# A change to a kernel

A Trainium2 kernel in raw Bass. Each change is traced through the code before it is run; then its result is given, and at the end why.

## The inputs

From the reference program:

~~~python
kernel_name = 'mk_prb_d2_jaxref_r8_4bf721'
~~~

The reference program's inputs, by name, type and shape:

~~~text
L0_attn_x: float32 [2, 1024, 512]
L0_attn_Wqkv: float32 [512, 384]
L0_attn_bqkv: float32 [384]
L0_attn_Wo: float32 [128, 512]
L0_attn_bo: float32 [512]
L0_ffn_W_res: float32 [16, 512]
L0_ffn_W_pre: float32 [4, 512]
L0_ffn_W_post: float32 [4, 512]
L0_ffn_H_res_base: float32 [4, 4]
L0_ffn_H_pre_base: float32 [4]
L0_ffn_H_post_base: float32 [4]
L0_ffn_gate: float32 [1]
L0_ffn_W_branch: float32 [128, 128]
L1_attn_Wq: float32 [4096, 512]
L1_attn_Wk_down: float32 [256, 512]
L1_attn_Wv_down: float32 [256, 512]
L1_attn_Wk_up: float32 [1024, 256]
L1_attn_Wv_up: float32 [1024, 256]
L1_attn_Wo: float32 [512, 4096]
L1_ffn_weight: float32 [512, 512]
L1_ffn_lora_A: float32 [8, 512, 16]
L1_ffn_lora_B: float32 [8, 16, 512]
L1_ffn_gw1: float32 [32, 512]
L1_ffn_gb1: float32 [32]
L1_ffn_ln_gamma: float32 [32]
L1_ffn_ln_beta: float32 [32]
L1_ffn_gw2: float32 [8, 32]
L1_ffn_gb2: float32 [8]
~~~

## The kernel

This version passes the check below. Parts that the changes do not touch are left out, as marked.

~~~python
from contextlib import ExitStack
import numpy as np
import concourse.bass as bass
from concourse import mybir
F32 = mybir.dt.float32
F32R = mybir.dt.float32r
BF16 = mybir.dt.bfloat16
ALU = mybir.AluOpType
ACT = mybir.ActivationFunctionType
AX = mybir.AxisListType
P = 128
B, S, HID = 2, 1024, 512
N = B * S
NT = N // P
TB = S // P
CH = HID // P
D = 128
LN_EPS = 1e-5
RMS_EPS = 1.1920929e-07
NS = 4
NZ = NS * NS
NLOG = NZ + 2 * NS
# ... lines 23 to 29 left out
LAT = D // 4
LATW = KV_HEADS * LAT
LC = LATW // P
KVW = KV_HEADS * D
EXP, TOPK, RANK = 8, 2, 16
GH = 4 * EXP
ALPHA = 1.0 / RANK
CAPACITY = int(3.0 * N / EXP)
# ... lines 38 to 40 left out
class Shared:
    def __init__(self, nc):
        self.nc, self.own, self.cleared = nc, [], []
    def semaphore(self, name):
        self.own.append(self.nc.alloc_semaphore(name))
# ... lines 46 to 53 left out
XT, WQ, WO, REST, SCALING, KEPT = 34, 66, 82, 98, 202, 204
def placed(nc, name, kb, shape, dt=F32):
    return nc.alloc_sbuf_tensor_at(name, shape, dt, offset=BASE + int(kb * 1024))
class Column:
    def __init__(self, nc, kb, end):
        self.nc, self.at, self.end = nc, kb, end
    def __call__(self, name, shape, dt=F32):
        kb = self.at
        bytes_ = (2 if dt == BF16 else 4) * int(np.prod(shape[1:]))
        self.at += -(-bytes_ // 32) * 32 / 1024
        assert self.at <= self.end, (name, self.at, self.end)
        return placed(self.nc, name, kb, shape, dt)
def mm3(pe, out, terms, start=True, stop=True):
    n = len(terms)
    for i, (wh, wl, xh, xl) in enumerate(terms):
        pe.matmul(out, wh, xh, start=start and i == 0, stop=False)
        pe.matmul(out, wh, xl, start=False, stop=False)
        last = pe.matmul(out, wl, xh, start=False, stop=stop and i == n - 1)
    return last
def f32(ap):
    return ap.bitcast(F32)
# ... lines 75 to 86 left out
def layer0_project(nc, a, m, bank):
    with ExitStack() as ctx:
        def sem(name):
            return m.semaphore(name)
# ... lines 91 to 97 left out
        sb = Column(nc, 196, SCALING)
# ... lines 99 to 108 left out
        xn, x1 = m.xn0, m.acc
# ... lines 110 to 112 left out
        st_done, mv_done, var_eps, rstd_ok, xn_ok = sem("a_st"), sem("a_mv"), sem("a_var"), sem("a_rstd"), sem("a_xn")
        square, rms_ok, bo_ok = sem("a_square"), sem("a_rms"), sem("a_bo")
        wl_hi, wl_lo, wq_hi, wq_lo = sem("a_wlhi"), sem("a_wllo"), sem("a_wqhi"), sem("a_wqlo")
        xT_mm, xT_hi, xT_lo = sem("a_xTmm"), sem("a_xThi"), sem("a_xTlo")
# ... lines 117 to 121 left out
        TQ = 4
# ... lines 123 to 144 left out
        def _(pool):
# ... lines 146 to 152 left out
            def rstd_of(n):
                cols = slice(TQ * n, TQ * n + TQ)
# ... lines 155 to 158 left out
            def rms_of(half):
                cols = slice(TB * half, TB * half + TB)
# ... lines 161 to 195 left out
        def _(dve):
            done = 0
            def after(ins):
                nonlocal done
                done += 1
                ins.then_inc(head_done, 1)
                dve.wait_ge(head_done, done)
# ... lines 203 to 213 left out
            def norm(t):
                if t % TQ == 0:
                    dve.wait_ge(rstd_ok, t // TQ + 1)
                    dve.wait_ge(mv_done, t + TQ)
                    if t == 3 * TQ:
                        dve.wait_ge(wq_lo, 1)
                dve.tensor_scalar(xn[:, t, :], x1[:, t, :], mv[:, t, 0:1], rstd[:, t:t + 1], ALU.subtract,
                                  ALU.mult).then_inc(xn_ok, 1)
            def low_xT(t):
                dve.wait_ge(xT_hi, t + 1)
                cols = slice(t * P, t * P + P)
                dve.tensor_tensor(xT0_l[:, :, cols], turn_bank(t)[:].rearrange("p (c t) -> p c t", c=CH),
                                  f32(xT0_h[:, :, cols]), ALU.subtract).then_inc(xT_lo, 1)
# ... lines 227 to 274 left out
        def _(act):
# ... lines 276 to 281 left out
            def high_xT(*tiles):
                for t in tiles:
                    act.wait_ge(xT_mm, t + 1)
                    act.activation(xT0_h[:, :, t * P:t * P + P], turn_bank(t)[:].rearrange("p (c t) -> p c t", c=CH),
                                   ACT.Copy).then_inc(xT_hi, 1)
# ... lines 287 to 343 left out
        def _(pe):
            pe.wait_ge(const, 5)
            def turn_x(*tiles):
                for t in tiles:
                    pe.wait_ge(xn_ok, t + 1)
                    if t >= 4:
                        pe.wait_ge(xT_lo, t - 3 if t < 10 else t - 1)
                    for c in range(CH):
                        last = pe.transpose(turn_bank(t)[:, c * P:(c + 1) * P], xn[:, t, c * P:(c + 1) * P], m.ident[:])
                    last.then_inc(xT_mm, 1)
            def product(bk, wh, wl, out, n):
                cols = slice(512 * n, 512 * n + 512)
# ... lines 356 to 371 left out
            def turn_v(n):
# ... lines 373 to 375 left out
                for k in range(TQ):
                    last = pe.transpose(bank[6][:, k * D:k * D + D], vT[:, k * P:k * P + P], m.ident[:])
                last.then_inc(v_mm, 1)
            def turn_lg(n):
# ... lines 380 to 382 left out
                for k in range(TQ):
                    last = pe.transpose(log_place(n)[:, k * NLOG:(k + 1) * NLOG], lgT[:, k * P:k * P + P], m.ident[0:NLOG, 0:NLOG])
# ... lines 385 to 419 left out
def layer0_mix(nc, a, m, bank, bank2):
    with ExitStack() as ctx:
        def sem(name):
            return m.semaphore(name)
        sb = Column(nc, 196, SCALING)
        UQ = 4
# ... lines 426 to 428 left out
        sm, row, col, lrow, lcol = m.sk_sum, m.sk_row, m.sk_col, m.sk_lrow, m.sk_lcol
# ... lines 430 to 439 left out
        xn, x1 = m.xn0, m.acc
# ... lines 441 to 448 left out
        part_ok, part_mm, added = sem("b_part"), sem("b_partmm"), sem("b_added")
        RW_MAX, RW_DONE, GATE, LATER_HEAD = 2, 5, 8, 13
        TURNS, WEIGHS = ((0, 1, 2), (3, 4), (5, 6), (7,)), ((0,), (1, 2), (3, 4), (5, 6, 7))
        FIRST_MAX, PER_UNIT = 3, 17
        BY_ACT, SHARE_SLOTS = range(TB - 3, TB), UQ
        CHUNKS = (SINKHORN_ITERS - SINKHORN_CHUNK - EARLY_HALVES // 2, SINKHORN_CHUNK)
        block = ctx.enter_context(nc.Block())
        @block.sync
        def _(sp):
# ... lines 458 to 469 left out
        def _(pool):
# ... lines 471 to 481 left out
        def _(dve):
            done = 0
            def after(ins):
                nonlocal done
                done += 1
                ins.then_inc(chain, 1)
                dve.wait_ge(chain, done)
# ... lines 489 to 526 left out
            for t in range(NT):
                at = FIRST_MAX + PER_UNIT * (t // UQ)
# ... lines 529 to 562 left out
            mixes, at = 0, 2 * sum(CHUNKS)
# ... lines 564 to 586 left out
        def _(act):
# ... lines 588 to 601 left out
            def take_y(n):
                act.wait_ge(y_mm, n + 1)
                act.activation(y[:, UQ * n:UQ * n + UQ, :].rearrange("p t d -> p (t d)"), bank[1][:], ACT.Copy).then_inc(y_ok, 1)
            def logs():
                act.wait_ge(factors, 1)
                act.activation(lrow[:], row[:], ACT.Ln).then_inc(logs_ok, 1)
                act.activation(lcol[:], col[:], ACT.Ln).then_inc(logs_ok, 1)
                act.wait_ge(z_ok, 1)
                act.activation(K[:], Z[:], ACT.Exp).then_inc(k_ok, 1)
            for unit in range(UNITS + 1):
                for qt in range(UQ):
                    if unit:
                        if qt == 0:
                            take_y(unit - 1)
                        for j in TURNS[qt]:
# ... lines 617 to 620 left out
                            act.activation(pT[:, n % PT_SLOTS, :], bank[n % 2][:], ACT.Copy).then_inc(t_ok, 1)
# ... lines 622 to 632 left out
                if unit:
                    act.wait_ge(pv_mm, TB * unit)
                    act.activation(oT[:], bank[6][:], ACT.Copy).then_inc(o_ok, 1)
# ... lines 636 to 641 left out
                if unit == 2:
                    act.wait_ge(m.ffn_in, 16 * 5)
                    for high, low in m.right[0][:-1]:
                        act.activation(high[:], f32(low[:]), ACT.Copy).then_inc(m.ffn_hi, 1)
# ... lines 646 to 656 left out
            act.activation(high[:], f32(low[:]), ACT.Copy).then_inc(m.ffn_hi, 1)
        @block.tensor
        def _(pe):
            def branch_in(n):
# ... lines 661 to 663 left out
                for k in range(UQ):
                    for j in range(NS):
                        last = pe.matmul(bank[0][:, k * P:(k + 1) * P], shares[:, k, j, :], m.ident[:], start=j == 0, stop=j == NS - 1)
                last.then_inc(xp_mm, 1)
            def branch(n):
                pe.wait_ge(xpT_ok, n + 1)
                for k in range(UQ):
                    last = pe.matmul(bank[1][:, k * P:(k + 1) * P], y[:, UQ * n + k, :], wbr[:], start=True, stop=True)
                last.then_inc(y_mm, 1)
            for unit in range(UNITS + 1):
                b, bp = unit * UQ // TB, (unit - 1) * UQ // TB
                for qt in range(UQ):
                    if unit < UNITS:
# ... lines 677 to 679 left out
                        for half in range(2):
                            ks = slice(b * S + 512 * half, b * S + 512 * half + 512)
                            last = pe.matmul(bank[2 + 2 * (t % 2) + half][:], m.q0[:, t * P:t * P + P], m.k0[:, ks], start=True, stop=True)
                        last.then_inc(s_mm, 1)
# ... lines 684 to 718 left out
            for n, t in enumerate(BY_ACT):
                for j in range(NS + 1):
                    e = (NS + 1) * n + j
                    pe.wait_ge(part_ok, NS * (e + 1))
                    if j == 0:
                        pe.matmul(bank[2 + n][:], m.ones[0:1, :], bo[:], start=True, stop=False)
                    pe.matmul(bank[2 + n][:], m.ident[:], shares[:, e % SHARE_SLOTS, :, :].rearrange("p i d -> p (i d)"), start=False,
                              stop=j == NS).then_inc(part_mm, 1)
def layer1_inputs(nc, a, m, bank, b):
    with ExitStack() as ctx:
        def sem(name):
            return m.semaphore(f"c{b}_{name}")
        def at(name, kb, shape, dt=F32):
            return placed(nc, f"{name}{b}", kb, shape, dt)
        first, final = b == 0, b == B - 1
        TQ, HALVES = 4, 2
        x1 = m.acc[:, TB * b:TB * b + TB, :]
        xT_h, xT_l = m.xT[b][:, 0], m.xT[b][:, 1]
        RIGHT = m.right[b]
        (gw1_h, gw1_l), (la_h, la_l), (lb_h, lb_l), (wf_h, wf_l), (dn_h, dn_l) = RIGHT
        up_h, up_l = at("up_h", 98, [P, 2, LC, KVW], F32R), at("up_l", 114, [P, 2, LC, KVW], F32R)
        cmp_h, cmp_l = at("cmp_h", 130, [P, 2 * LC, S], F32R), at("cmp_l", 146, [P, 2 * LC, S], F32R)
        SLOTS = 4
        xn, st_kv = at("xn1", 162, [P, TB, HID]), at("kv_out", 162, [P, SLOTS, 2, 512], F32R)
        tmpT = at("tmpT", 190, [P, S])
        tmpT_first = at("tmpT_first", 178, [P, S])
        dn_parts = tuple(x[:].rearrange("p c (g k e) -> p c g k e", g=KV_HEADS, k=2) for x in (dn_h, dn_l))
# ... lines 746 to 762 stand in the diff
        w_in, const, w_lo, w_hi = sem("w_in"), sem("const"), sem("w_lo"), sem("w_hi")
        p_in = [sem(f"p_in{i}") for i in range(6)]
        parts_out = sem("parts_out")
        st_done, mv_done, var_eps, rstd_ok, xn_ok = sem("st"), sem("mv"), sem("var"), sem("rstd"), sem("xn")
        xT_mm, xT_hi, xT_lo = sem("xTmm"), sem("xThi"), sem("xTlo")
        h_mm, hT_ok, ht_mm, h_ok, lr_mm, lr_ok = (sem(n) for n in ("hmm", "hT", "htmm", "h", "lrmm", "lr"))
        main_mm, main_ok = sem("main"), sem("mainok")
        chain, hvar, hrstd, diff, ediff, cnt_mm = (sem(n) for n in ("chain", "hvar", "hrstd", "diff", "ediff", "cnt"))
        dn_mm, dn_hi, dn_ok = sem("dnmm"), sem("dnhi"), sem("dnok")
# ... lines 772 to 785 stand in the diff
            sp.dma_start(small[:], a["small1"]).then_inc(w_in, 16)
            if first:
                sp.dma_start(bo[:], a["small0"][:, 3 + NLOG:SMALL0]).then_inc(bo_in, 16)
                for kv in range(2):
                    sp.dma_start(f32(up_l[:, kv, :, :]), m.up_s[:, kv, :, :]).then_inc(p_in[kv], 16)
                sp.wait_ge(w_lo, 8)
                for k, (high, low) in enumerate(RIGHT):
                    sp.dma_start(m.parts[k][:, 0], f32(high[:])).then_inc(parts_out, 16)
                    sp.dma_start(m.parts[k][:, 1], f32(low[:])).then_inc(parts_out, 16)
                sp.wait_ge(w_lo, 16)
                for k, up in enumerate((up_h, up_l)):
                    sp.dma_start(m.up_parts[:, k], f32(up[:])).then_inc(parts_out, 16)
            else:
                for k in (3, 0, 1, 4, 2):
                    for j, part in enumerate(RIGHT[k]):
                        sp.dma_start(f32(part[:]), m.parts[k][:, j]).then_inc(p_in[k], 16)
                for k, up in enumerate((up_h, up_l)):
                    sp.dma_start(f32(up[:]), m.up_parts[:, k]).then_inc(p_in[5], 16)
            for w, (kind, i, n) in enumerate(ups):
                sp.wait_ge(kv_lo, w + 1)
                if kind == "k":
                    sp.dma_start(m.k_s[b * KV_HEADS + n, :, :, i * 512:i * 512 + 512], f32(st_kv[:, w % SLOTS])).then_inc(stored[w % SLOTS], 16)
                else:
                    dst = m.v_s[b, :, :, i, 4 * n:4 * n + 4, :].rearrange("p k g d -> p k (g d)")
# ... lines 810 to 826 stand in the diff
                sp.wait_ge(parts_out, 16 * 12)
                sp.wait_ge(spilled, 16)
        @block.gpsimd
        def _(pool):
            pool.memset(mhalf[:], -0.5).then_inc(const, 1)
            for e in range(EXP):
                pool.memset(rev[:, :, e:e + 1], float(EXP - e)).then_inc(const, 1)
            pool.wait_ge(const, 1 + EXP)
            def split_low(high, low):
                pool.tensor_tensor(low, f32(low), f32(high), ALU.subtract).then_inc(w_lo, 1)
            for n in range(HALVES):
                if first:
                    pool.wait_ge(m.ffn_hi, 5)
                    for c in (2 * n, 2 * n + 1):
                        split_low(wf_h[:, c], wf_l[:, c])
                cols = slice(TQ * n, TQ * n + TQ)
                pool.wait_ge(mv_done, TQ * (n + 1))
                pool.tensor_scalar(veps[:, cols], mv[:, cols, 1], 1.0, LN_EPS, ALU.mult, ALU.add).then_inc(var_eps, 1)
                pool.wait_ge(var_eps, n + 1)
                pool.tensor_tensor(rstd[:, cols], veps[:, cols], mhalf[:, cols], ALU.pow).then_inc(rstd_ok, 1)
            if first:
                for high, low in ((gw1_h, gw1_l), (la_h, la_l), (dn_h, dn_l), (lb_h, lb_l)):
                    split_low(high[:], low[:])
                for kv in range(2):
                    pool.wait_ge(p_in[kv], 16)
                    for c in range(LC):
                        for k in range(2):
                            ks = slice(512 * k, 512 * k + 512)
                            pool.tensor_tensor(up_h[:, kv, c, ks], f32(up_l[:, kv, c, ks]), m.zero[:].to_broadcast([P, 512]), ALU.add).then_inc(w_hi, 1)
                            pool.wait_ge(w_hi, 4 * kv + 2 * c + k + 1)
                            pool.tensor_tensor(up_l[:, kv, c, ks], f32(up_l[:, kv, c, ks]), f32(up_h[:, kv, c, ks]), ALU.subtract).then_inc(w_lo, 1)
                pool.wait_ge(bo_in, 16)
                for t in range(TB, NT):
                    pool.tensor_tensor(m.acc[:, t, :], m.acc[:, t, :], bo[:], ALU.add).then_inc(bo_ok, 1)
# ... lines 861 to 865 left out
        def latent_parts(d, bk):
            pr, n = downs[d]
            for half in range(2):
                for odd in range(2):
                    rows = slice(odd * 64, odd * 64 + 64)
                    cols = slice((2 * pr + half) * P + n * 64, (2 * pr + half) * P + n * 64 + 64)
                    src = bk[half * 64:half * 64 + 64, :].rearrange("p (t r q) -> p r q t", r=4, q=2)[:, :, odd, :]
                    yield cmp_h[rows, :, cols], cmp_l[rows, :, cols], src
        @block.vector
        def _(dve):
            def stats(n):
                for t in range(TQ * n, TQ * n + TQ):
                    dve.bn_stats(stat[:, t, :], x1[:, t, :]).then_inc(st_done, 1)
# ... lines 879 to 881 left out
            def norm(t):
                dve.wait_ge(rstd_ok, t // TQ + 1)
                dve.wait_ge(mv_done, t // TQ * TQ + TQ)
                dve.tensor_scalar(xn[:, t, :], x1[:, t, :], mv[:, t, 0:1], rstd[:, t:t + 1], ALU.subtract,
                                  ALU.mult).then_inc(xn_ok, 1)
            def low_xT(t):
                dve.wait_ge(xT_hi, t + 1)
# ... lines 889 to 898 stand in the diff
            def low_latent(d):
                dve.wait_ge(dn_hi, d + 1)
                for high, low, src in latent_parts(d, bank[DOWN_BANKS[d % 3]]):
                    last = dve.tensor_tensor(low, src, f32(high), ALU.subtract)
                last.then_inc(dn_ok, 1)
# ... lines 904 to 910 stand in the diff
                steps += 1
                ins.then_inc(chain, 1)
                dve.wait_ge(chain, steps)
            wide = lambda x: x.unsqueeze(2).to_broadcast([P, TB, GH])
            along = lambda x: x.unsqueeze(1).to_broadcast([P, TB, GH])
            bc = lambda x: x.unsqueeze(2).to_broadcast([P, TB, EXP])
            def gating():
                dve.wait_ge(h_ok, HALVES)
# ... lines 919 to 921 left out
                after(dve.tensor_tensor(h[:], h[:], wide(hstat[:, 0, :]), ALU.subtract))
# ... lines 923 to 942 left out
                for k in range(TOPK):
# ... lines 944 to 949 left out
                    after(dve.tensor_tensor(pick[:, :, k, :], score[:], bc(best[:]), ALU.is_equal))
                    if k + 1 < TOPK:
                        after(dve.scalar_tensor_tensor(out=gates[:], in0=pick[:, :, k, :], scalar=-1e38, in1=gates[:],
                                                       op0=ALU.mult, op1=ALU.add))
                    yield
                dve.tensor_tensor(best[:], top[:, 1, :], top[:, 0, :], ALU.subtract).then_inc(diff, 1)
                after(dve.tensor_reduce(m.counts[:, b], pick.rearrange("p t k e -> p (k e) t"), AX.X, ALU.add))
                if final:
                    dve.tensor_tensor(m.counts[:, 0], m.counts[:, 0], m.counts[:, 1], ALU.add).then_inc(diff, 1)
# ... lines 959 to 961 left out
                after(dve.tensor_scalar(tg[:, 0, :], tg[:, 1, :], 1.0, None, ALU.add))
                after(dve.reciprocal(tg[:, 0, :], tg[:, 0, :]))
                yield
                after(dve.tensor_tensor(tg[:, 1, :], tg[:, 1, :], tg[:, 0, :], ALU.mult))
                for k in range(TOPK):
                    after(dve.tensor_tensor(pick[:, :, k, :], pick[:, :, k, :], bc(tg[:, k, :]), ALU.mult))
# ... lines 968 to 1027 stand in the diff
                act.wait_ge(xT_mm, t + 1)
                act.activation(xT_h[:, :, t * P:t * P + P], bank[t % 2][:].rearrange("p (c t) -> p c t", c=CH),
                               ACT.Copy).then_inc(xT_hi, 1)
            def hidden(n):
                act.wait_ge(h_mm, n + 1)
                if n:
                    act.wait_ge(ht_mm, n)
                act.activation(hT[:], bank[2][0:GH, :], ACT.Identity, bias=gb1).then_inc(hT_ok, 1)
                act.wait_ge(lr_mm, n + 1)
                act.activation(tmpT[:, 512 * n:512 * n + 512], bank[3][:], ACT.Copy).then_inc(lr_ok, 1)
            def high_latent(d):
                act.wait_ge(dn_mm, d + 1)
# ... lines 1040 to 1071 stand in the diff
                pe.wait_ge(xn_ok, t + 1)
                if t >= 2:
                    pe.wait_ge(xT_lo, t - 1)
# ... lines 1075 to 1089 stand in the diff
                if n:
                    pe.wait_ge(hT_ok, n)
                    pe.wait_ge(lr_ok, n)
                elif first:
                    pe.wait_ge(w_lo, 6)
                else:
                    pe.wait_ge(p_in[0], 32)
                    pe.wait_ge(p_in[1], 32)
                for bk, (high, low), done in ((2, (gw1_h, gw1_l), h_mm), (3, (la_h, la_l), lr_mm)):
                    mm3(pe, bank[bk][:], [(high[:, c, :], low[:, c, :], xT_h[:, c, cols], xT_l[:, c, cols])
                                          for c in range(CH)]).then_inc(done, 1)
            def turn_h(n):
                pe.wait_ge(hT_ok, n + 1)
                if n:
                    pe.wait_ge(h_ok, n)
                for k in range(TQ):
                    last = pe.transpose(bank[7][:, k * GH:(k + 1) * GH], hT[:, k * P:(k + 1) * P], m.ident[0:GH, 0:GH])
                last.then_inc(ht_mm, 1)
            def down(d):
# ... lines 1109 to 1115 stand in the diff
                w = lambda x, c: x[:, c, 2 * pr:2 * pr + 2, :, :].rearrange("p g k e -> p (g k e)")
                x = lambda x, c: x[:, c, n * 512:n * 512 + 512]
                mm3(pe, bank[DOWN_BANKS[d % 3]][:], [(w(dn_parts[0], c), w(dn_parts[1], c), x(xT_h, c), x(xT_l, c))
                                                     for c in range(CH)]).then_inc(dn_mm, 1)
            def up(w):
                kind, i, n = ups[w]
                if w == 0:
                    pe.wait_ge(dn_ok, len(downs))
                    pe.wait_ge(lr_ok, HALVES)
# ... lines 1125 to 1132 stand in the diff
                    ks, ts = slice(n * D, n * D + D), slice(i * 512, i * 512 + 512)
                    terms = [(up_h[:, 0, c, ks], up_l[:, 0, c, ks], cmp_h[:, c, ts], cmp_l[:, c, ts]) for c in range(LC)]
                else:
                    if first and i == 0:
# ... lines 1137 to 1185 stand in the diff
            return m.semaphore(f"{name}{b}")
        HALF = S // 2
        ITERS = KV_HEADS
        named = Column(nc, REST, KEPT)
        def sb(name, shape, dt=F32):
            return named(f"{name}{b}", shape, dt)
        xT = m.xT[b]
        wq, wo, wq_in, wq_ok, wo_in = m.wq[b], m.wo[b], m.wq_in[b], m.wq_ok[b], m.wo_in[b]
        keys = sb("keys", [P, 2, S], F32R)
        vals = sb("vals", [P, 2, TB, D], F32R)
        q = sb("q", [P, 2, REP, S], F32R)
        probs = [sb("probs_even", [P, REP, S]), sb("probs_odd", [P, REP, S - P])]
        causal = sb("causal", [P, S], BF16)
        PT_SLOTS = 3
        pT = sb("pT", [P, PT_SLOTS, 2, REP * P], F32R)
        oT = sb("oT", [P, 2, 2, REP * P], F32R)
        free = sb("free", [P, 4])
        nmax, rsum, rinv = (sb(n, [P, TB, REP]) for n in ("nmax", "rsum", "rinv"))
# ... lines 1204 to 1239 left out
        def q_bank(k, first=False):
# ... lines 1241 to 1251 left out
        def steps(last):
# ... lines 1253 to 1294 left out
            for u in range(1, TB):
                n = TB - u + 1
                turns = [("turn", u - 1, k) for k in range(n)]
                rest = []
                for k in range(n):
                    rest += turns[k + LAG:k + LAG + 1] + [("weigh", u - 1, k)]
                first, second = len(rest) // 3, len(rest) * 2 // 3
# ... lines 1302 to 1352 left out
        def _(sp):
# ... lines 1354 to 1403 left out
        def _(pool):
# ... lines 1405 to 1469 left out
        def _(dve):
            def query_low(k, n, first=False):
                h, cols = q_place(k)
# ... lines 1473 to 1497 left out
            def body(it, last):
                for kind, *arg in steps(last):
# ... lines 1500 to 1506 left out
                    if kind == "max":
                        h = arg[1]
                        off, n, _ = columns(u)
# ... lines 1510 to 1547 left out
        def _(act):
            def query_high(k, n, first=False):
                h, cols = q_place(k)
                act.wait_ge(q_mm, n)
                act.activation(q[:, 0, h, cols], q_bank(k, first), ACT.Copy, scale=SCALE).then_inc(q_hi, 1)
            def body(it, last):
                for kind, *arg in steps(last):
                    u = arg[0]
                    if kind == "probs":
                        h = arg[1]
                        off, n, _ = columns(u)
# ... lines 1559 to 1569 left out
                    elif kind == "heads":
                        act.wait_ge(pv_mm, it * TILES + (PV0 + first_tile(u + 1)))
                        act.activation(oT[:, u % 2, 0, :], bank[O_BANK], ACT.Copy).then_inc(o_hi, 1)
# ... lines 1573 to 1588 left out
        def _(pe):
            def queries(k, chunks, first=False):
                h, cols = q_place(k)
# ... lines 1592 to 1594 left out
            def body(it, last):
                for kind, *arg in steps(last):
                    u = arg[0]
                    if kind == "scores":
# ... lines 1599 to 1609 left out
                        slot = bank2[2 * (h % 2)]
# ... lines 1611 to 1639 left out
                    elif kind == "project":
# ... lines 1641 to 1646 left out
                        mm3(pe, w_bank(u), [(oT[:, u % 2, 0, h * P:(h + 1) * P], oT[:, u % 2, 1, h * P:(h + 1) * P],
                                             wo[:, 0, h, :], wo[:, 1, h, :]) for h in range(REP)]).then_inc(w_mm, 1)
                    elif kind == "query":
# ... lines 1650 to 1653 left out
                        elif u >= REP:
                            if u == REP:
                                pe.wait_ge(wq_ok, it * CH + 2 * CH)
                            pe.wait_ge(x_add, it * TB + (X0 + int(u) - 1))
                        if u < QS - 1:
                            queries(u, range(CH)).then_inc(q_mm, 1)
                        elif u == QS - 1:
                            queries(u, range(1))
                        else:
                            queries(int(u), range(1, CH)).then_inc(q_mm, 1)
            pe.wait_ge(wq_ok, CH)
            for k in range(REP):
                queries(REP + k, range(CH), True).then_inc(q_mm, 1)
# ... lines 1667 to 1669 left out
def program(nc, a, out):
    with ExitStack() as ctx:
        psum = ctx.enter_context(nc.psum_tensor("psum", [P, 8 * 512], F32))
        bank = [psum[:, 512 * i:512 * i + 512] for i in range(8)]
        bank2 = [psum[:, 512 * i:512 * i + 1024] for i in range(7)]
        m = Shared(nc)
        m.acc = placed(nc, "acc", 0, [P, NT, HID])
        consts = Column(nc, 32, XT)
        m.ident, m.ones, m.zero = consts("ident", [P, P]), consts("ones", [P, P]), consts("zero", [P, 1])
# ... lines 1679 to 1684 left out
        m.pick, m.counts = kept("pick", [P, B, TB, TOPK, EXP]), kept("counts", [P, B, TOPK * EXP])
        m.allowed = kept("allowed", [P, TOPK, EXP])
# ... lines 1687 to 1691 left out
        m.wq_s, m.wo_s = internal("wq_copy", (KV_HEADS, P, CH, REP * D)), internal("wo_copy", (KV_HEADS, P, REP, HID))
# ... lines 1693 to 1696 left out
        m.parts = [internal("gw1_parts", (P, 2, CH, P)), internal("la_parts", (P, 2, CH, P)), internal("lb_parts", (P, 2, HID)),
                   internal("wf_parts", (P, 2, CH, HID)), internal("dn_parts", (P, 2, CH, HID))]
        m.up_parts = internal("up_parts", (P, 2, 2, LC, KVW))
        m.k_s = internal("k_parts", (B * KV_HEADS, P, 2, S))
        m.v_s = internal("v_parts", (B, P, 2, TB, KV_HEADS, D))
# ... lines 1702 to 1704 left out
        m.w_hi, m.wq_in, m.wq_ok, m.wo_in = ([ctx.enter_context(nc.semaphore(f"{n}{b}")) for b in range(B)]
                                             for n in ("w_hi", "wq_in", "wq_ok", "wo_in"))
        m.xn0 = placed(nc, "xn0", 98, [P, NT, HID])
        m.q0, m.k0, m.v0 = placed(nc, "q0", 130, [P, N]), placed(nc, "k0", 138, [P, N]), placed(nc, "v0", 146, [P, NT, D])
        m.logits = placed(nc, "logits", 194, [P, NT, NLOG])
        m.xT, m.wq, m.wo, m.right = [], [], [], []
        for b in range(B):
            m.xT.append(placed(nc, f"xT{b}", XT, [P, 2, CH, S], F32R))
            m.wq.append(placed(nc, f"wq{b}", WQ, [P, 2, CH, REP * D], F32R))
            m.wo.append(placed(nc, f"wo{b}", WO, [P, 2, REP, HID], F32R))
            places = ((178, "gw1", [P, CH, P]), (182, "la", [P, CH, P]), (186, "lb", [P, HID]), (WO, "wf", [P, CH, HID]),
# ... lines 1716 to 1724 stand in the diff
        m.end_stage()
        for b in range(B):
            layer1_inputs(nc, a, m, bank, b)
            m.end_stage()
            layer1_attention(nc, a, m, bank, bank2, out, b)
            if b < B - 1:
                m.end_stage()
def laid_out(x):
# ... lines 1733 to 1739 left out
    G = KV_HEADS
    base = np.concatenate([x["L0_ffn_H_res_base"].reshape(-1), x["L0_ffn_H_pre_base"], x["L0_ffn_H_post_base"]])
    w_log = np.concatenate([x["L0_ffn_W_res"], x["L0_ffn_W_pre"], x["L0_ffn_W_post"]]).T
    down = np.stack([x["L1_attn_Wk_down"], x["L1_attn_Wv_down"]]).reshape(2, G, LAT, HID).transpose(3, 1, 0, 2)
# ... lines 1744 to 1778 left out
~~~

## The check

Each version is built for the chip and then run in the instruction-level simulator with its race detector on. The run must end, and the outputs must be finite and agree with the reference within bounds. A version can fail by a data race, a semaphore race, a deadlock, NaN or inf, wrong values, a read of memory that it has not written, or a refusal by the build. The simulator fills memory that was never written with NaN and refuses most reads of bytes that still belong to an earlier tile.

## Change 1, to the kernel above

~~~diff
--- before.py
+++ after.py
@@ -746,17 +746,23 @@
         col = Column(nc, 194, KEPT)
         sb = lambda name, shape, dt=F32: col(f"{name}{b}", shape, dt)
         small = sb("small1", [P, SMALL1])
+        tw_h = [at(f"tw_h{i}_", 182 + 2 * i, [P, 512], F32R) for i in range(2)]
+        tw = [x[:, 512 * k:512 * k + 512] for x in (tmpT_first, tmpT) for k in range(2)]
+        if final:
+            wexp = sb("wexp", [P, TQ, EXP, RANK])
         gamma, beta = small[:, 0:GH], small[:, GH:2 * GH]
         gw2 = small[:, 2 * GH:2 * GH + EXP * GH].rearrange("p (e g) -> p e g", e=EXP)
         gb2, gb1 = small[:, SMALL1 - EXP - 1:SMALL1 - 1], small[0:GH, SMALL1 - 1:SMALL1]
         stat, mv = sb("st1", [P, TB, 6]), sb("mv1", [P, TB, 2])
         veps, rstd, mhalf = sb("veps1", [P, TB]), sb("rstd1", [P, TB]), sb("mhalf1", [P, TB])
+        h_at = col.at
         h, hs = sb("h", [P, TB, GH]), sb("hs", [P, TB, GH])
         hstat = sb("hstat", [P, 3, TB])
         gates, score, rev = sb("gates", [P, TB, EXP]), sb("score", [P, TB, EXP]), sb("rev", [P, TB, EXP])
         top, best, tg = sb("top", [P, TOPK, TB]), sb("best", [P, TB]), sb("tg", [P, TOPK, TB])
-        allowed = sb("allowed", [P, TOPK, EXP])
+        hT_at = col.at
         hT = sb("hT", [GH, 512])
+        tw_l = [at("tw_l_even", hT_at, [P, 512], F32R), at("tw_l_odd", h_at, [P, 512], F32R)]
         pick = m.pick[:, b]
         if first:
             bo, bo_in, bo_ok = sb("bo1", [P, HID]), sem("bo_in"), sem("bo_ok")
@@ -772,14 +778,21 @@
         kv_mm, kv_hi, kv_lo = sem("kvmm"), sem("kvhi"), sem("kvlo")
         stored = [sem(f"stored{i}") for i in range(SLOTS)]
         spilled, tmp_in = sem("spilled"), sem("tmp_in")
-        wx_ok, wx_mm, tw_ok, tw_hi, tw_lo, lora_mm, lora_ok = (
-            sem(n) for n in ("wx", "wxmm", "tw", "twhi", "twlo", "lora", "loraok"))
+        wx_ok, wx_mm, tw_ok, tw_hi, tw_lo = (sem(n) for n in ("wx", "wxmm", "tw", "twhi", "twlo"))
         downs = [(pr, n) for n in range(2) for pr in range(KV_HEADS // 2)]
         up_keys = [(n, hk) for n in range(2) for hk in range(KV_HEADS)]
         up_vals = [(j, n) for j in range(TB) for n in range(2)]
         ups = [("k", *u) for u in up_keys] + [("v", *u) for u in up_vals]
-        DOWN_BANKS, UP_BANKS, MAIN_BANKS = (6, 0, 1), (6, 0, 1, 2, 3, 7), (4, 5)
-        GATE_EXP = 18
+        DOWN_BANKS, MAIN_BANKS, SHARE_BANK = (6, 0, 1), (4, 5), 0
+        UP_BANKS = (6, 0, 1, 2, 3, 7) if first else (6, 1, 2, 3, 7)
+        UB = len(UP_BANKS)
+        GATE_EXP = 8 if first else 12
+        MAINS = TB if first else 6
+        SUMS = [("main", t) for t in range(MAINS)]
+        if final:
+            SUMS += [("lora", t) for t in range(TB + MAINS)] + [("both", t) for t in range(MAINS, TB)]
+        TOTAL = len(SUMS)
+        place_of = {what: p for p, what in enumerate(SUMS)}
         block = ctx.enter_context(nc.Block())
         @block.sync
         def _(sp):
@@ -810,17 +823,17 @@
                     sp.dma_start(dst, f32(st_kv[:, w % SLOTS])).then_inc(stored[w % SLOTS], 16)
                 if w == 8:
                     sp.wait_ge(dn_mm, len(downs))
-                    sp.wait_ge(main_mm, TB)
                     if first:
                         sp.wait_ge(parts_out, 16 * 12)
                     sp.dma_start(f32(m.wq[b][:, 1]), m.wq_s[0]).then_inc(m.wq_in[b], 16)
-                    sp.dma_start(f32(m.wo[b][:, 1]), m.wo_s[0]).then_inc(m.wo_in[b], 16)
                 if w == 2:
                     if first:
                         sp.wait_ge(lr_ok, HALVES)
                         sp.dma_start(m.tmp_s, tmpT[:]).then_inc(spilled, 16)
                     else:
                         sp.dma_start(tmpT_first[:], m.tmp_s).then_inc(tmp_in, 16)
+            sp.wait_ge(main_mm, TOTAL)
+            sp.dma_start(f32(m.wo[b][:, 1]), m.wo_s[0]).then_inc(m.wo_in[b], 16)
             for i in range(SLOTS):
                 sp.wait_ge(stored[i], 16 * len(range(i, len(ups), SLOTS)))
             if first:
@@ -889,10 +902,14 @@
                 cols = slice(t * P, t * P + P)
                 dve.tensor_tensor(xT_l[:, :, cols], bank[t % 2][:].rearrange("p (c t) -> p c t", c=CH),
                                   f32(xT_h[:, :, cols]), ALU.subtract).then_inc(xT_lo, 1)
-            def add_main(t):
-                dve.wait_ge(main_mm, t + 1)
-                dve.wait_ge(xn_ok, t + 1)
-                dve.tensor_tensor(x1[:, t, :], x1[:, t, :], bank[MAIN_BANKS[t % 2]][:], ALU.add).then_inc(main_ok, 1)
+            def add_sum(p):
+                kind, t = SUMS[p]
+                x = m.acc[:, t, :] if kind == "lora" else x1[:, t, :]
+                dve.wait_ge(main_mm, p + 1)
+                dve.wait_ge(xn_ok, t + 1 if kind != "lora" else TB)
+                if kind == "lora" and t >= TB:
+                    dve.wait_ge(main_ok, place_of["main", t - TB] + 1)
+                dve.tensor_tensor(x, x, bank[MAIN_BANKS[p % 2]][:], ALU.add).then_inc(main_ok, 1)
             def hidden(n):
                 dve.wait_ge(ht_mm, n + 1)
                 dve.tensor_copy(h[:, TQ * n:TQ * n + TQ, :], bank[7][:, 0:TQ * GH].rearrange("p (t g) -> p t g", t=TQ)).then_inc(h_ok, 1)
@@ -904,7 +921,7 @@
             def low_kv(w):
                 slot = w % SLOTS
                 dve.wait_ge(kv_hi, w + 1)
-                dve.tensor_tensor(st_kv[:, slot, 1, :], bank[UP_BANKS[w % 6]], f32(st_kv[:, slot, 0, :]), ALU.subtract).then_inc(kv_lo, 1)
+                dve.tensor_tensor(st_kv[:, slot, 1, :], bank[UP_BANKS[w % UB]], f32(st_kv[:, slot, 0, :]), ALU.subtract).then_inc(kv_lo, 1)
             steps = 0
             def after(ins):
                 nonlocal steps
@@ -968,60 +985,82 @@
                     yield
             stats(0)
             stats(1)
+            def weigh_picks(k):
+                weigh = m.allowed[:, k, :].unsqueeze(1).unsqueeze(1).to_broadcast([P, B, TB, EXP])
+                after(dve.tensor_tensor(m.pick[:, :, :, k, :], m.pick[:, :, :, k, :], weigh, ALU.mult))
+            def allow():
+                dve.wait_ge(cnt_mm, 1)
+                after(dve.tensor_scalar(m.allowed[:].rearrange("p k e -> p (k e)"), bank[MAIN_BANKS[0]][:, 0:TOPK * EXP], float(CAPACITY), ALPHA,
+                                        ALU.is_le, ALU.mult))
+                weigh_picks(0)
+            def join_picks():
+                weigh_picks(1)
+                dve.tensor_tensor(m.pick[:, :, :, 0, :], m.pick[:, :, :, 0, :], m.pick[:, :, :, 1, :], ALU.add).then_inc(diff, 1)
+            def weigh_low_rank(n):
+                dve.wait_ge(wx_mm, n + 1)
+                if n == 0:
+                    dve.wait_ge(tmp_in, 16)
+                if n == 2:
+                    dve.wait_ge(lr_ok, HALVES)
+                dve.tensor_tensor(tw[n], tw[n], bank[SHARE_BANK][:], ALU.mult).then_inc(tw_ok, 1)
+            def low_rank_low(n):
+                if n >= 2:
+                    dve.wait_ge(main_mm, place_of["lora", TQ * (n - 2) + TQ - 1] + 1)
+                dve.wait_ge(tw_hi, n + 1)
+                dve.tensor_tensor(tw_l[n % 2][:], tw[n], f32(tw_h[n % 2][:]), ALU.subtract).then_inc(tw_lo, 1)
             for t in range(TQ):
                 norm(t)
             low_xT(0)
             low_xT(1)
-            for t in range(TB):
-                if t + TQ < TB:
-                    norm(t + TQ)
-                if t + 2 < TB:
-                    low_xT(t + 2)
-                if t < 4:
-                    add_main(t)
-                if t == 6:
-                    hidden(0)
-            for d in range(len(downs)):
-                low_latent(d)
+            norm(4)
+            low_xT(2)
+            add_sum(0)
+            norm(5)
+            low_xT(3)
+            add_sum(1)
+            norm(6)
+            low_xT(4)
+            hidden(0)
+            norm(7)
+            low_xT(5)
+            add_sum(2)
+            low_xT(6)
+            add_sum(3)
+            low_xT(7)
+            low_latent(0)
+            low_latent(1)
             hidden(1)
             rest = gating()
-            for t in range(TQ, TB):
-                add_main(t)
+            next(rest)
+            for d in range(2, len(downs)):
+                low_latent(d)
                 next(rest)
+            for p in range(TQ, MAINS):
+                add_sum(p)
+                next(rest)
+                next(rest)
+            added = MAINS
             for w in range(len(ups)):
                 low_kv(w)
                 next(rest, None)
-            for _ in rest:
-                pass
+                if final:
+                    if w == 15:
+                        allow()
+                    if w == 16:
+                        join_picks()
+                    if w in (19, 22, 27, 30):
+                        weigh_low_rank((19, 22, 27, 30).index(w))
+                    if w in (21, 24, 29):
+                        low_rank_low((21, 24, 29).index(w))
+                    if w in (23, 25, 26, 28, 31):
+                        add_sum(added)
+                        added += 1
+            assert next(rest, None) is None
             if final:
-                weigh = lambda k: m.allowed[:, k, :].unsqueeze(1).unsqueeze(1).to_broadcast([P, B, TB, EXP])
-                dve.wait_ge(cnt_mm, 1)
-                after(dve.tensor_scalar(m.allowed[:].rearrange("p k e -> p (k e)"), bank[4][:, 0:TOPK * EXP], float(CAPACITY), ALPHA,
-                                        ALU.is_le, ALU.mult))
-                for k in range(TOPK):
-                    after(dve.tensor_tensor(m.pick[:, :, :, k, :], m.pick[:, :, :, k, :], weigh(k), ALU.mult))
-                after(dve.tensor_tensor(m.pick[:, :, :, 0, :], m.pick[:, :, :, 0, :], m.pick[:, :, :, 1, :], ALU.add))
-                for n in range(2 * HALVES):
-                    if n:
-                        dve.wait_ge(wx_mm, n)
-                    src = m.pick[:, n // 2, n % 2 * TQ:n % 2 * TQ + TQ, 0, :]
-                    dve.tensor_copy(m.wexp[:], src.unsqueeze(3).to_broadcast([P, TQ, EXP, RANK])).then_inc(wx_ok, 1)
-                    dve.wait_ge(wx_mm, n + 1)
-                    if n == 0:
-                        dve.wait_ge(tmp_in, 16)
-                    if n == 2:
-                        dve.wait_ge(lr_ok, HALVES)
-                    if n:
-                        dve.wait_ge(tw_lo, n)
-                    src = (tmpT_first, tmpT)[n // 2][:, n % 2 * 512:n % 2 * 512 + 512]
-                    dve.tensor_tensor(m.tw[:], src, bank[0][:], ALU.mult).then_inc(tw_ok, 1)
-                    dve.wait_ge(tw_hi, n + 1)
-                    dve.tensor_tensor(m.tw_l[:], m.tw[:], f32(m.tw_h[:]), ALU.subtract).then_inc(tw_lo, 1)
-                    for t in range(TQ * n, TQ * n + TQ):
-                        dve.wait_ge(lora_mm, t + 1)
-                        if t == 0:
-                            dve.wait_ge(main_ok, TB)
-                        dve.tensor_tensor(m.acc[:, t, :], m.acc[:, t, :], bank[MAIN_BANKS[t % 2]][:], ALU.add).then_inc(lora_ok, 1)
+                add_sum(added)
+                low_rank_low(3)
+                for p in range(added + 1, TOTAL):
+                    add_sum(p)
         @block.scalar
         def _(act):
             def high_xT(t):
@@ -1040,32 +1079,42 @@
                 for high, _, src in latent_parts(d, bank[DOWN_BANKS[d % 3]]):
                     last = act.activation(high, src, ACT.Copy)
                 last.then_inc(dn_hi, 1)
+            def spread(n):
+                act.wait_ge(diff, 3)
+                if n:
+                    act.wait_ge(wx_mm, n)
+                src = m.pick[:, n // 2, n % 2 * TQ:n % 2 * TQ + TQ, 0, :]
+                act.activation(wexp[:], src.unsqueeze(3).to_broadcast([P, TQ, EXP, RANK]), ACT.Copy).then_inc(wx_ok, 1)
+            def low_rank_high(n):
+                act.wait_ge(tw_ok, n + 1)
+                if n >= 2:
+                    act.wait_ge(main_mm, place_of["lora", TQ * (n - 2) + TQ - 1] + 1)
+                act.activation(tw_h[n % 2][:], tw[n], ACT.Copy).then_inc(tw_hi, 1)
             act.wait_ge(w_in, 16)
-            for t in range(TQ + 2):
+            for t in range(TQ):
                 high_xT(t)
-            high_xT(6)
-            high_xT(7)
             hidden(0)
-            for d in range(TQ):
-                high_latent(d)
+            for t in range(TQ, TB):
+                high_xT(t)
+            high_latent(0)
             hidden(1)
-            for d in range(TQ, 2 * TQ):
+            for d in range(1, 2 * TQ):
                 high_latent(d)
             for w in range(len(ups)):
                 slot = w % SLOTS
                 act.wait_ge(kv_mm, w + 1)
                 if w >= SLOTS:
                     act.wait_ge(stored[slot], 16 * (w // SLOTS))
-                act.activation(st_kv[:, slot, 0, :], bank[UP_BANKS[w % 6]], ACT.Copy).then_inc(kv_hi, 1)
+                act.activation(st_kv[:, slot, 0, :], bank[UP_BANKS[w % UB]], ACT.Copy).then_inc(kv_hi, 1)
                 if w == GATE_EXP:
                     act.wait_ge(diff, 1)
                     act.activation(tg[:, 1, :], best[:], ACT.Exp).then_inc(ediff, 1)
+                if final and w in (17, 19, 24, 27):
+                    spread((17, 19, 24, 27).index(w))
+                if final and w in (20, 23, 28):
+                    low_rank_high((20, 23, 28).index(w))
             if final:
-                for n in range(2 * HALVES):
-                    act.wait_ge(tw_ok, n + 1)
-                    if n:
-                        act.wait_ge(lora_mm, TQ * n)
-                    act.activation(m.tw_h[:], m.tw[:], ACT.Copy).then_inc(tw_hi, 1)
+                low_rank_high(3)
         @block.tensor
         def _(pe):
             def turn_x(t):
@@ -1075,15 +1124,35 @@
                 for c in range(CH):
                     last = pe.transpose(bank[t % 2][:, c * P:(c + 1) * P], xn[:, t, c * P:(c + 1) * P], m.ident[:])
                 last.then_inc(xT_mm, 1)
-            def main(t):
-                pe.wait_ge(xT_lo, t + 1)
-                if t == 0:
-                    pe.wait_ge(w_lo, 4) if first else pe.wait_ge(p_in[3], 32)
-                if t >= 2:
-                    pe.wait_ge(main_ok, t - 1)
+            def sums(p):
+                kind, t = SUMS[p]
                 ts = slice(t * P, t * P + P)
-                mm3(pe, bank[MAIN_BANKS[t % 2]][:], [(xT_h[:, c, ts], xT_l[:, c, ts], wf_h[:, c, :], wf_l[:, c, :])
-                                                     for c in range(CH)]).then_inc(main_mm, 1)
+                if p >= 2:
+                    pe.wait_ge(main_ok, p - 1)
+                if kind != "lora":
+                    pe.wait_ge(xT_lo, t + 1)
+                    if p == 0:
+                        pe.wait_ge(w_lo, 4) if first else pe.wait_ge(p_in[3], 32)
+                    last = mm3(pe, bank[MAIN_BANKS[p % 2]][:], [(xT_h[:, c, ts], xT_l[:, c, ts], wf_h[:, c, :], wf_l[:, c, :]) for c in range(CH)],
+                               stop=kind == "main")
+                if kind != "main":
+                    tile = t if kind == "lora" else TB + t
+                    n, cols = tile // TQ, slice(tile % TQ * P, tile % TQ * P + P)
+                    pe.wait_ge(tw_lo, n + 1)
+                    if tile == 0:
+                        pe.wait_ge(p_in[2], 32)
+                    last = mm3(pe, bank[MAIN_BANKS[p % 2]][:], [(tw_h[n % 2][:, cols], tw_l[n % 2][:, cols], lb_h[:], lb_l[:])], start=kind == "lora")
+                last.then_inc(main_mm, 1)
+            def count():
+                pe.wait_ge(diff, 2)
+                pe.matmul(bank[MAIN_BANKS[0]][:, 0:TOPK * EXP], m.ones[:], m.counts[:, 0], start=True, stop=True).then_inc(cnt_mm, 1)
+            def turn_shares(n):
+                pe.wait_ge(wx_ok, n + 1)
+                if n:
+                    pe.wait_ge(tw_ok, n)
+                for k in range(TQ):
+                    last = pe.transpose(bank[SHARE_BANK][:, k * P:(k + 1) * P], wexp[:, k, :, :].rearrange("p e r -> p (e r)"), m.ident[:])
+                last.then_inc(wx_mm, 1)
             def products(n):
                 cols = slice(512 * n, 512 * n + 512)
                 pe.wait_ge(xT_lo, TQ * (n + 1))
@@ -1109,7 +1178,9 @@
                 pr, n = downs[d]
                 if d == 0:
                     pe.wait_ge(w_lo, 7) if first else pe.wait_ge(p_in[4], 32)
-                if d < 3:
+                if d == 0:
+                    pe.wait_ge(xT_lo, TQ)
+                elif d < 3:
                     pe.wait_ge(xT_lo, TB)
                 else:
                     pe.wait_ge(dn_ok, d - 2)
@@ -1125,8 +1196,8 @@
                     pe.wait_ge(h_ok, HALVES)
                     if not first:
                         pe.wait_ge(p_in[5], 32)
-                if w >= 6:
-                    pe.wait_ge(kv_lo, w - 5)
+                if w >= UB:
+                    pe.wait_ge(kv_lo, w - UB + 1)
                 if kind == "k":
                     if first and i == 0 and n in (0, 4):
                         pe.wait_ge(w_lo, 11 + n // 4)
@@ -1137,49 +1208,42 @@
                         pe.wait_ge(w_lo, 16)
                     ts, vs = slice(i * P, i * P + P), slice(n * 512, n * 512 + 512)
                     terms = [(cmp_h[:, LC + c, ts], cmp_l[:, LC + c, ts], up_h[:, 1, c, vs], up_l[:, 1, c, vs]) for c in range(LC)]
-                mm3(pe, bank[UP_BANKS[w % 6]], terms).then_inc(kv_mm, 1)
+                mm3(pe, bank[UP_BANKS[w % UB]], terms).then_inc(kv_mm, 1)
             turn_x(0)
             turn_x(1)
-            for t in range(TQ):
-                main(t)
-                turn_x(t + 2)
+            sums(0)
+            turn_x(2)
+            sums(1)
+            turn_x(3)
+            products(0)
+            turn_x(4)
+            sums(2)
+            turn_x(5)
+            turn_h(0)
             turn_x(6)
+            sums(3)
             turn_x(7)
-            products(0)
-            for d in range(TQ):
+            down(0)
+            products(1)
+            down(1)
+            turn_h(1)
+            for d in range(2, len(downs)):
                 down(d)
-                if d == 0:
-                    turn_h(0)
-            products(1)
-            for d in range(TQ, 2 * TQ):
-                down(d)
-                if d == TQ:
-                    turn_h(1)
-            for t in range(TQ, TB):
-                main(t)
+            for p in range(TQ, MAINS):
+                sums(p)
+            made = MAINS
             for w in range(len(ups)):
                 up(w)
-            if final:
-                pe.wait_ge(diff, 2)
-                pe.matmul(bank[4][:, 0:TOPK * EXP], m.ones[:], m.counts[:, 0], start=True, stop=True).then_inc(cnt_mm, 1)
-                for n in range(2 * HALVES):
-                    pe.wait_ge(wx_ok, n + 1)
-                    if n:
-                        pe.wait_ge(tw_ok, n)
-                    else:
-                        pe.wait_ge(kv_lo, len(ups))
-                    for k in range(TQ):
-                        last = pe.transpose(bank[0][:, k * P:(k + 1) * P], m.wexp[:, k, :, :].rearrange("p e r -> p (e r)"), m.ident[:])
-                    last.then_inc(wx_mm, 1)
-                    pe.wait_ge(tw_lo, n + 1)
-                    if n == 0:
-                        pe.wait_ge(p_in[2], 32)
-                    for t in range(TQ * n, TQ * n + TQ):
-                        k = t % TQ
-                        if t >= 2:
-                            pe.wait_ge(lora_ok, t - 1)
-                        ts = slice(k * P, k * P + P)
-                        mm3(pe, bank[MAIN_BANKS[t % 2]][:], [(m.tw_h[:, ts], m.tw_l[:, ts], lb_h[:], lb_l[:])]).then_inc(lora_mm, 1)
+                if final:
+                    if w == 13:
+                        count()
+                    if w in (18, 21, 26, 29):
+                        turn_shares((18, 21, 26, 29).index(w))
+                    if w in (22, 24, 25, 27, 30):
+                        sums(made)
+                        made += 1
+            for p in range(made, TOTAL):
+                sums(p)
 def layer1_attention(nc, a, m, bank, bank2, out, b):
     with ExitStack() as ctx:
         def sem(name):
@@ -1716,9 +1780,6 @@
                       (WQ, "dn", [P, CH, HID]))
             m.right.append([tuple(placed(nc, f"{name}_{part}{b}", kb + k * shape[-1] * (shape[1] if len(shape) > 2 else 1) / 256, shape, F32R)
                                   for k, part in enumerate("hl")) for kb, name, shape in places])
-        late = Column(nc, 130, 146)
-        m.wexp, m.tw = late("wexp", [P, TB // 2, EXP, RANK]), late("tw", [P, 512])
-        m.tw_h, m.tw_l = late("tw_h", [P, 512], F32R), late("tw_l", [P, 512], F32R)
         layer0_project(nc, a, m, bank)
         m.end_stage()
         layer0_mix(nc, a, m, bank, bank2)
~~~

### Trace

1. Hunks in order.
 - 746: adds `tw_h` (182, 184 KB), `tw` views over `tmpT_first`/`tmpT`, `wexp` (final only), and `tw_l` over `hT_at` and `h_at`; drops the local `allowed`.
 - 772: drops `lora_mm`/`lora_ok`; five UP banks in the final batch, SHARE_BANK 0, GATE_EXP 8/12, and the `SUMS` list.
 - 810: the `wo` DMA moves behind `main_mm >= TOTAL`.
 - 889, 904: `add_sum`; `low_kv` uses `% UB`.
 - 968: a new DVE order with the tail inside the up loop.
 - 1040: ACT gains `spread` and `low_rank_high`.
 - 1075 to 1137: PE gains `sums`, `count` and `turn_shares`, and a new order.
 - 1716: `m.wexp`, `m.tw`, `m.tw_h`, `m.tw_l` go.

2. Does the column fit? It runs from 194 KB to 204 KB, 10240 bytes. With GH=32, SMALL1=329, padded to 1344. Final: 1344+2048 (`wexp`)+192+64+96=3744 (`h_at`); +2048+96+768+160=6816 (`hT_at`); +2048=8864. The first batch has `bo1` in place of `wexp`, also 8864. It fits.

3. Do the overlays hit live data? `tw_h` at 182 to 186 covers `la_h`, `la_l`, last read by `products(1)`; ACT passed `lr_mm >= 2` in `hidden(1)` before `low_rank_high(0)`. `tw_l_even` covers `hT`: the last reader, `turn_h(1)`, raises `ht_mm` to 2, which DVE waits for in `hidden(1)`. `tw_l_odd` covers `h` and `hs`, first written at w=24, after 11+25=36 gating steps; gating is DVE's own, chained by `after`. `lb` sits at 186 to 190 and `tmpT` at 190 to 194, both untouched.

4. `wf` lies at WO, and the "both" sums read it late. Could `wo` overwrite it? The DMA into `wo[:, 1]` now stands after `sp.wait_ge(main_mm, TOTAL)`. `wq` overwrites `dn` only, after `dn_mm` 8. Closed.

5. Early order. PE runs turn 0, 1, sums(0), turn 2, sums(1), turn 3, products(0), turn 4, sums(2), turn 5, turn_h(0), turn 6, sums(3), turn 7. products(0) needs `xT_lo` 4; DVE's `low_xT(3)` needs add_sum(0) and `xT_hi` 4, and ACT does tiles 0 to 3 before `hidden(0)`. DVE `hidden(0)` needs turn_h(0), which follows turn_x(5): `xn_ok` 6 and `xT_lo` 4 are already met. turn_x(7) needs `xT_lo` 6 from low_xT(5), which follows `norm(7)`; neither needs turn_x(7). No cycle.

6. `down(0)` waits only `xT_lo` 4. With n=0 it reads columns 0 to 511, and its bank 6 has no earlier user in the printed stage code. `down(1)` into bank 0 waits `xT_lo` 8, past the last transpose read. ACT does high_latent(0), then hidden(1), while PE does down(0), products(1), down(1), turn_h(1); each wait points backwards.

7. Up banks: (6,1,2,3,7) with `kv_lo >= w - UB + 1`; w=5 waits 1 and reuses bank 6. Bank 0 is left to shares; down 7 used it last and `up(0)` waits `dn_ok` 8. Consecutive shares wait `tw_ok` n. Closed.

8. Can the gate stall? Gating steps taken before the ups: final 1+6+4=11, first 1+6+8=15. After `low_kv(GATE_EXP)`: 11+13=24 and 15+9=24; the old code had 4+19=23 at w=18. So `diff` 1 arrives no later in steps than ACT needs. If DVE waits `ediff` at step e, ACT must reach w=12 with only e-11 `kv_lo`; `stored` of w=8 asks for 9, so e must be 20 or more, where the old code asked for 19. Lines 923 to 942 and 959 to 961 are left out, so one step of slack is not shown. The old gate sat at step 23, which suggests a later e, without proving it.

9. Does the join come after the picks are weighted by `tg`? `diff` lands by step 23; at most three further yields fit in 959 to 961, then two more steps to the second pick, 28 at most. `join_picks` at w=16 follows step 28. `weigh_picks(0)` at w=15 may precede a `tg` product, but multiplications commute, and the counts were reduced before `diff` 2. `count` after up(13) needs `diff` 2, reachable since DVE can run to w=13. Its bank 4 was read by add_sum(4), earlier on DVE than the `diff` increment; the Trainium skill's PSUM page gives VectorE a strict FIFO queue.

10. SUMS in the final batch: main 0 to 5 at p 0 to 5, lora 0 to 13 at p 6 to 19, both 6 and 7 at p 20, 21; TOTAL 22.
 - w=17: ACT spread(0), `diff` 3 from w=16. w=18: PE turn_shares(0).
 - w=19: DVE weigh(0); ACT spread(1) after `wx_mm` 1.
 - w=20: ACT high(0). w=21: DVE low(0); PE turn_shares(1).
 - w=22: PE sums(6), `tw_lo` 1, `main_ok` 5; DVE weigh(1).
 - w=23: add_sum(6); ACT high(1). w=24: sums(7), low(1), spread(2).
 - w=25: sums(8), add_sum(7). w=26: turn_shares(2), add_sum(8).
 - w=27: sums(9) with `main_ok` 8; DVE weigh(2); spread(3).
 - w=28: high(2) waits `main_mm` 10, which sums(9) gave; add_sum(9).
 - w=29: low(2), turn_shares(3). w=30: sums(10), weigh(3). w=31: add_sum(10).

 Every wait is met by a trip at or before its own.

11. The tail. DVE does add_sum(11), giving `main_ok` 12; sums(12) and sums(13) wait 11 and 12 and bring `main_mm` to 14. `low_rank_low(3)` and `low_rank_high(3)` wait for place 6+7, plus 1 = 14. Then sums(18), tile 12, waits `tw_lo` 4. No cycle here, and slot n=3 is free because lora tiles 4 to 7 are done.

12. Values: the "both" group opens with start on the main terms (`stop=False`), then adds lora with `start=False` in the same bank, so one accumulation group holds. Lora tile 8 is `m.acc[:, 8]`, that is `x1[:, 0]`, and waits `main_ok` for main 0. Tiles 14 and 15 map to n=3, columns 256 and 384. The in-place `tw` is read by ACT after `tw_ok` and by DVE after `tw_hi`.

13. New operands: ACT copies a stride-0 broadcast into `wexp` in SBUF; the previous contents were transposed by `wx_mm` n. `weigh_low_rank` has one PSUM input, which the PSUM page allows. `m.allowed` exists at the `kept` line and is written in `allow` before use.

14. Weighing: no race, bank clash or stale read was found, and the slot counts agree over first, middle and last trips. The riskiest new access is `tw_h`/`tw_l` reuse at n=2 and 3, closed by the wait on `place_of["lora", TQ * (n - 2) + TQ - 1] + 1`. The remaining doubt is the unseen gating step count against GATE_EXP, which would show as a deadlock. The forecast is a pass.

Verdict before the run: it passes the check (chance of passing: 86 in 100).

### Result

The version passed the check. It also gave the right result on a Trainium2 chip.

## Why change 1 passed

A near version read memory that it had not written, or went out of bounds:

~~~text
RuntimeError: Attempt to read data for sbuf tensor tw0_1_11433 (id: 153) accessed memory that's potentially conflicting with
  - tmpT_first1_11428 (line 56, 
~~~

From that version to this one (the hunks that bear on the fault; 3 others are left out):

~~~diff
--- before.py
+++ after.py
@@ -748,11 +748,7 @@
         small = sb("small1", [P, SMALL1])
         tw_h = [at(f"tw_h{i}_", 182 + 2 * i, [P, 512], F32R) for i in range(2)]
+        tw = [x[:, 512 * k:512 * k + 512] for x in (tmpT_first, tmpT) for k in range(2)]
         if final:
             wexp = sb("wexp", [P, TQ, EXP, RANK])
-        tw, tw_l = [], []
-        for n in range(4):
-            kb = (178, 190)[n // 2] + n % 2 * 2
-            tw.append(at(f"tw{n}_", kb, [P, 512]))
-            tw_l.append(at(f"tw_l{n}_", kb, [P, 512], F32R))
         gamma, beta = small[:, 0:GH], small[:, GH:2 * GH]
         gw2 = small[:, 2 * GH:2 * GH + EXP * GH].rearrange("p (e g) -> p e g", e=EXP)
@@ -1004,8 +1003,10 @@
                 if n == 2:
                     dve.wait_ge(lr_ok, HALVES)
-                dve.tensor_tensor(tw[n][:], tw[n][:], bank[SHARE_BANK][:], ALU.mult).then_inc(tw_ok, 1)
+                dve.tensor_tensor(tw[n], tw[n], bank[SHARE_BANK][:], ALU.mult).then_inc(tw_ok, 1)
             def low_rank_low(n):
+                if n >= 2:
+                    dve.wait_ge(main_mm, place_of["lora", TQ * (n - 2) + TQ - 1] + 1)
                 dve.wait_ge(tw_hi, n + 1)
-                dve.tensor_tensor(tw_l[n][:], tw[n][:], f32(tw_h[n % 2][:]), ALU.subtract).then_inc(tw_lo, 1)
+                dve.tensor_tensor(tw_l[n % 2][:], tw[n], f32(tw_h[n % 2][:]), ALU.subtract).then_inc(tw_lo, 1)
             for t in range(TQ):
                 norm(t)
~~~

The easiest place to break was the in-place low-rank product. The DMA fills those bytes as `tmpT_first`: `sp.dma_start(tmpT_first[:], m.tmp_s).then_inc(tmp_in, 16)`. The right line is `tw = [x[:, 512 * k:512 * k + 512] for x in (tmpT_first, tmpT) for k in range(2)]`: slices of the two tensors that receive the data, so `weigh_low_rank` reads under the writing name, after `dve.wait_ge(tmp_in, 16)`.

The near version instead placed new tensors with `tw.append(at(f"tw{n}_", kb, [P, 512]))`; for n=0 that is 178 KB, the start of `tmpT_first`. `weigh_low_rank(0)`, with `tw[n][:]` as input, read bytes that had last been written through `tmpT_first`. The message names the read tensor `tw0_1` and the conflicting `tmpT_first1`. The rule, from the task's check and the message, is that bytes belong to the tensor that last wrote them and that the simulator refuses most reads of them through another tensor; for such a read the same address and a correct wait do not help. The kernel before the change sliced `(tmpT_first, tmpT)[n // 2]` directly, which protected it.

The other overlays, `tw_h`, `tw_l_even` and `tw_l_odd`, are written under their own names before being read. The near version on a chip: not run; address and wait being the same, likely harmless there.

The trace in hindsight. The forecast was right. Steps 10 and 11 decided it: the recount agrees, with 22 sums, `main_mm` 14 before slot reuse for n=3, and `tw_lo` 4 for tile 12. Steps 3 and 12 closed overlays and the order of `tw` reads, but no step said that `tw` must remain a view of the tensor that the DMA filled; step 14 ranked `tw_h`/`tw_l` reuse as riskiest instead. Steps 3, 8 and 9 rested partly on left-out gating lines. The result settles step 8's doubt: e-11 with 9 needed gives e of at least 20, and no deadlock occurred. It also supports step 9's bound of 28 steps before `join_picks`.

To carry over. When a change reuses an SBUF region in place, check that the first read goes through the tensor that was written, or a slice of it, and not through a new tensor placed at the same address.
